# A change to a kernel

A Trainium2 kernel in raw Bass. Each change is traced through the code before it is run; then its result is given, and at the end why.

## The inputs

From the reference program:

~~~python
kernel_name = 'mk_macaron_d4_jaxref_r8_7e680e'
~~~

The reference program's inputs, by name, type and shape:

~~~text
L0_attn_x: float32 [4, 1024, 128]
L0_attn_Wq: float32 [128, 128]
L0_attn_Wk: float32 [128, 128]
L0_attn_Wv: float32 [128, 128]
L0_attn_Wfc: float32 [128, 128]
L0_ffn_router_w: float32 [8, 128]
L0_ffn_w1: float32 [8, 512, 128]
L0_ffn_b1: float32 [8, 512]
L0_ffn_w2: float32 [8, 128, 512]
L0_ffn_b2: float32 [8, 128]
L1_attn_w_qkv: float32 [128, 384]
L1_attn_w_out: float32 [128, 128]
L1_attn_b_out: float32 [128]
L1_ffn_w_gate: int32 [384, 128]
L1_ffn_w_up: int32 [384, 128]
L1_ffn_w_down: int32 [128, 384]
L2_attn_Wq: float32 [128, 128]
L2_attn_bq: float32 [128]
L2_attn_Wk: float32 [128, 128]
L2_attn_bk: float32 [128]
L2_attn_Wv: float32 [128, 128]
L2_attn_bv: float32 [128]
L2_attn_gamma: float32 []
L2_ffn_router_w: float32 [128, 8]
L2_ffn_router_b: float32 [8]
L2_ffn_w1: float32 [8, 128, 512]
L2_ffn_b1: float32 [8, 512]
L2_ffn_w2: float32 [8, 512, 128]
L2_ffn_b2: float32 [8, 128]
L3_attn_time_maa_x: float32 [128]
L3_attn_time_maa_w: float32 [128]
L3_attn_time_maa_k: float32 [128]
L3_attn_time_maa_v: float32 [128]
L3_attn_time_maa_r: float32 [128]
L3_attn_time_maa_g: float32 [128]
L3_attn_time_maa_w1: float32 [128, 160]
L3_attn_time_maa_w2: float32 [5, 32, 128]
L3_attn_time_decay: float32 [128]
L3_attn_time_decay_w1: float32 [128, 64]
L3_attn_time_decay_w2: float32 [64, 128]
L3_attn_time_faaaa: float32 [16, 8]
L3_attn_W_r: float32 [128, 128]
L3_attn_W_k: float32 [128, 128]
L3_attn_W_v: float32 [128, 128]
L3_attn_W_g: float32 [128, 128]
L3_attn_W_o: float32 [128, 128]
L3_attn_ln_gamma: float32 [128]
L3_attn_ln_beta: float32 [128]
L3_ffn_W_r: float32 [128, 128]
L3_ffn_W_k: float32 [128, 128]
L3_ffn_W_v: float32 [128, 128]
L3_ffn_mu_r: float32 [128]
L3_ffn_mu_k: float32 [128]
~~~

## The kernel

This version passes the check below. Parts that the changes do not touch are left out, as marked.

~~~python
from contextlib import ExitStack
import numpy as np
import concourse.bass as bass
import concourse.mybir as mybir
F32 = mybir.dt.float32
BF16 = mybir.dt.bfloat16
I32 = mybir.dt.int32
U32 = mybir.dt.uint32
ALU = mybir.AluOpType
ACT = mybir.ActivationFunctionType
AX = mybir.AxisListType
P = 128
B, S, D = 4, 1024, 128
T = B * S
CH = 512
TPC = CH // P
NCH = T // CH
E = 8
FF = 512
# ... lines 20 to 27 left out
ROWS = E * REGION
# ... lines 29 to 32 left out
def need(eng, sem, count):
    if isinstance(count, int) and count <= 0:
        return
    eng.wait_ge(sem, count)
def bcast(ap, shape):
    return ap.broadcast_to(shape)
def per_token(ap, n):
    return bcast(ap[:].rearrange("p (t a) -> p t a", a=1), [P, TPC, n])
class Chain:
    def __init__(self, eng, sem, start):
        self.eng, self.sem, self.count = eng, sem, start
    def then(self, ins):
        ins.then_inc(self.sem, 1)
        self.count = self.count + 1
    def wait(self):
        need(self.eng, self.sem, self.count)
# ... lines 49 to 66 left out
def open_net(nc, st, ins):
    n = Net()
    n.ins = ins
    def sb(name, shape, dt=F32):
        return st.enter_context(nc.sbuf_tensor(name, shape, dt))
# ... lines 72 to 109 left out
class Norm:
    def __init__(self, nc, st, net, tag, dest, route, across=False, settled=False, joint=False, deep=False):
        self.across, self.settled, self.joint = across, settled, joint
        def sb(name, shape, dt=F32):
            return st.enter_context(nc.sbuf_tensor(f"{tag}_norm_{name}", shape, dt))
# ... lines 115 to 132 left out
        self.xn = sb("xn", [P, XRING, TOPK, TPC, XCOLS] if route else [P, self.depth, CH])
# ... lines 134 to 147 left out
            self.over = sb("over", [P, E, NTT])
# ... lines 149 to 195 left out
    def apply(self, dve, c):
        nc = self.nc
        dve.wait_ge(self.rstd_ready, c + 1)
        if not self.settled:
            need(dve, self.xn_ready, c - self.depth + 1)
        nc.vector.scalar_tensor_tensor(self.small(self.shifts, c), self.small(self.mvs, c)[:, :, 0], -1.0,
                                       self.rstd_at(c), ALU.mult, ALU.mult).then_inc(self.shift_ready, 1)
    def spread(self, act, c):
        nc = self.nc
        act.wait_ge(self.shift_ready, c + 1)
        if self.route:
            need(act, self.turned, c - XRING + 1)
            need(act, self.scattered[c % XRING], 16 * TPC * TOPK * (c // XRING))
        elif not self.settled:
            need(act, self.turned, c - self.depth + 1)
        x, rows = self.view(self.net.x, c), self.turned_rows(c)
        for i in range(TPC):
            ins = nc.scalar.activation(rows[:, i, :], x[:, i, :], ACT.Identity, bias=self.small(self.shifts, c)[:, i:i + 1],
                                       scale=self.rstd_at(c)[:, i:i + 1])
        ins.then_inc(self.xn_ready, 1)
# ... lines 216 to 220 left out
        ins = self.nc.scalar.activation(rows[:, i, :], x[:, i, :], ACT.Identity,
                                        bias=self.small(self.shifts, c)[:, i:i + 1],
                                        scale=self.rstd_at(c)[:, i:i + 1])
        if i == TPC - 1:
            ins.then_inc(self.xn_ready, 1)
    def pick(self, dve, c, bias):
# ... lines 227 to 229 left out
        def first_of(logits, top, found, one):
# ... lines 231 to 334 left out
    def rstd_pow(self, pool, c):
        pool.wait_ge(self.var_ready, c + 1)
        if not self.settled:
            need(pool, self.xn_ready, c - self.depth + 1)
        self.nc.gpsimd.tensor_tensor(self.rstd_at(c), self.ve_at(c), self.net.nhalf[:],
                                     ALU.pow).then_inc(self.rstd_ready, 1)
# ... lines 341 to 365 left out
    def scatter(self, pool, c, tiles=range(TPC)):
        pool.wait_ge(self.placed, c + 1)
        pool.wait_ge(self.doubled, 2 * (c + 1))
        for i in tiles:
            for k in range(TOPK):
                n = self.tile_at(c, i) * TOPK + k
                self.nc.gpsimd.indirect_dma_start(
                    out=self.net.xs_rows, out_offset=bass.IndirectOffsetOnAxis(ap=self.net.pos[:, n:n + 1], axis=0),
                    in_=self.xn[:, c % XRING, k, i, :], in_offset=None).then_inc(self.scattered[c % XRING], 16)
# ... lines 375 to 377 left out
    def turn(self, pe, c):
# ... lines 379 to 381 left out
        xn = self.turned_rows(c)
# ... lines 383 to 414 left out
    def keep(self, act, c, spread=True):
# ... lines 416 to 418 left out
        if self.route:
            need(act, self.logits_ready, c)
            self.nc.scalar.activation(self.xs[:], self.tbank[:], ACT.Copy).then_inc(self.kept, 1)
            rows = self.xn[:, c % XRING]
            self.nc.scalar.activation(rows[:, 1, :, 0:D], rows[:, 0, :, 0:D], ACT.Copy).then_inc(self.doubled, 1)
            self.nc.scalar.activation(rows[:, :, :, D], self.view(self.net.back_row, c, TOPK).rearrange("p t k -> p k t"),
                                      ACT.Copy).then_inc(self.doubled, 1)
        else:
            self.nc.scalar.activation(self.view(self.dest, c), self.tbank[:].rearrange("p (t d) -> p t d", d=D),
                                      ACT.Copy).then_inc(self.kept, 1)
# ... lines 429 to 467 left out
    ins = net.ins
    return [(net.w1, ins[layer + "_w1"]), (net.bs, ins[layer + "_bs"]), (net.w2, ins[layer + "_w2"])]
def load_stage(nc, net, router):
    ins = net.ins
    with Scope(nc) as st:
        norm = Norm(nc, st, net, "ln0", net.xnT[0], True, joint=True)
# ... lines 474 to 478 left out
        first = [(net.ident, ins["ident"]), (net.rconst, ins["rconst"]), (net.L0_rw, ins["L0_rw"]), (net.tri, ins["tri"]),
# ... lines 480 to 514 left out
        def _(act):
            act.wait_ge(first_loaded, 16 * len(first))
# ... lines 517 to 543 left out
        def _(pe):
            pe.wait_ge(first_loaded, 16 * len(first))
# ... lines 546 to 558 left out
        def _(dve):
            dve.wait_ge(first_loaded, 16 * len(first))
# ... lines 561 to 580 left out
def moe_stage(nc, net, tag, layer, func, dest):
    with Scope(nc) as st:
        norm = Norm(nc, st, net, tag, dest, False) if dest is not None else None
        part = Part(nc, st, tag)
# ... lines 585 to 608 left out
        def _(sp):
            for i in range(SLOTS):
                if i % GROUP == 0:
                    first = slot_values(sp, net.slot_row, i, ROWS - P)
                need(sp, y_kept, i - RING + 1)
                sp.dma_start(xr[:, i % RING, :], net.xs_rows[bass.ds(first[i % GROUP], P), :]).then_inc(loaded[i % RING], 16)
# ... lines 615 to 624 left out
        def _(pe):
# ... lines 626 to 646 left out
            for s in range(SLOTS + 2):
# ... lines 648 to 652 left out
                if i >= 0:
                    if i % GROUP == 0:
                        first = slot_values(pe, net.slot_w, i, (E - 1) * FF)
# ... lines 656 to 659 left out
        def _(act):
            def prepare(i):
                need(act, hid_ready, i - WRING + 1)
                nc.scalar.activation(wr[:, i % WRING, :], w1[:, bass.ds(first[i % GROUP], FF)], ACT.Copy).then_inc(w_kept, 1)
                act.wait_ge(turned, i + 1)
                nc.scalar.activation(xT[:, i % 3, :], tbank[i % 2][:, 0:P], ACT.Copy).then_inc(xT_kept, 1)
            first = slot_values(act, net.slot_w, 0, (E - 1) * FF)
            prepare(0)
            prepare(1)
            for i in range(SLOTS):
                if i + 2 < SLOTS:
                    if (i + 2) % GROUP == 0:
                        first = slot_values(act, net.slot_w, i + 2, (E - 1) * FF)
# ... lines 673 to 688 left out
        def _(dve):
# ... lines 690 to 718 left out
            at = {}
# ... lines 720 to 746 left out
H = 16
HD = D // H
class Part:
    def __init__(self, nc, st, tag):
        self.nc, self.st, self.tag = nc, st, tag
    def sb(self, name, shape, dt=F32):
        return self.st.enter_context(self.nc.sbuf_tensor(f"{self.tag}_{name}", shape, dt))
# ... lines 754 to 758 left out
        part = Part(nc, st, tag + "_in")
        self.norm = Norm(nc, st, net, tag + "_in", dest, False, across=across, deep=bufs > 1)
        self.norm.tbank = bank
# ... lines 762 to 783 left out
def head_mix_stage(nc, net, tag, src, dest, router):
    with Scope(nc) as st:
        norm = Norm(nc, st, net, tag, dest, True)
        front = Returned(nc, st, net, tag, src, net.bank[6], bufs=1)
        part = Part(nc, st, tag)
# ... lines 789 to 793 left out
        top, den, rden = part.sb("top", [P, 2, H]), part.sb("den", [P, 2, H]), part.sb("rden", [P, 2, H])
# ... lines 795 to 799 left out
        qkv_bank, s_bank, m_bank, y_bank = net.bank[0:2], net.bank[2:4], net.bank[4:6], net.bank[6]
# ... lines 801 to 817 left out
        def _(pe):
# ... lines 819 to 825 left out
            def sum_scores(n):
# ... lines 827 to 831 left out
                ins.then_inc(s_ready, 1)
# ... lines 833 to 848 left out
            def project(c):
                pe.wait_ge(mixT_kept, c + 1)
                for i in range(TPC):
                    s = slice(i * P, (i + 1) * P)
                    ins = nc.tensor.matmul(y_bank[:, s], mixT[:, s], net.L0_wfc[:], start=True, stop=True)
                ins.then_inc(y_ready, 1)
# ... lines 855 to 887 left out
        def _(act):
            def keep(n):
                at = D if is_summed(n) else 2 * D
                act.wait_ge(qkv_ready, n + 1)
                need(act, mixed, n - KV + 1)
                nc.scalar.activation(kv[:, n % KV, :], qkv_bank[n % 2][:, at:at + 2 * D], ACT.Copy).then_inc(kv_kept, 1)
# ... lines 894 to 901 left out
            def keep_mix(c):
                need(act, y_ready, c)
                act.wait_ge(mix_turned, c + 1)
                nc.scalar.activation(mixT[:], y_bank[:], ACT.Copy).then_inc(mixT_kept, 1)
# ... lines 906 to 938 left out
        def _(pool):
            def times_values(n):
# ... lines 941 to 946 left out
                nc.gpsimd.tensor_tensor(prod_pv[:, a % 2, :].rearrange("p (t h d) -> p t h d", h=H, d=HD),
                                        bcast(p.rearrange("p t (h z) -> p t h z", z=1), shape),
                                        bcast(v.rearrange("p (t z) d -> p t z d", z=1), shape), ALU.mult).then_inc(pv_done, 1)
# ... lines 950 to 972 left out
        def _(dve):
            STEPS = 3
            chain = Chain(dve, own, 0)
            def times_keys(n):
                dve.wait_ge(kv_kept, n + 1)
                need(dve, s_ready, n - QK + 1)
                at = D if is_summed(n) else 0
                shape = [P, HD, H, H]
                q, k = grid(qkv_bank[n % 2][:, 0:D], H), grid(kv[:, n % KV, at:at + D], H)
                nc.vector.tensor_tensor(prod_qk[:, n % QK, :].rearrange("p (d h t) -> p d h t", h=H, t=H),
                                        bcast(q.rearrange("p d (h z) -> p d h z", z=1), shape),
                                        bcast(k.rearrange("p (d z) t -> p d z t", z=1), shape), ALU.mult).then_inc(qk_done, 1)
            def below_top(n):
                s = grid(s_bank[n % 2][:, 0:HH], H)
                dve.wait_ge(s_ready, n + 1)
                need(dve, logit_ready, n - 1)
                chain.then(nc.vector.tensor_reduce(top[:, n % 2, :], s, AX.X, ALU.max))
                chain.wait()
# ... lines 991 to 993 left out
            def share(n):
                dve.wait_ge(exp_ready, n + 1)
                chain.then(nc.vector.tensor_reduce(den[:, n % 2, :], grid(prob_of(n), H), AX.X, ALU.add))
                chain.wait()
                chain.then(nc.vector.reciprocal(rden[:, n % 2, :], den[:, n % 2, :]))
            def scale(n):
                c, i = divmod(n, TPC)
                need(dve, mix_turned, c - 1)
                chain.wait()
                nc.vector.tensor_tensor(grid(mixed_tiles[:, c % 2, i * P:(i + 1) * P], HD), grid(m_bank[n % 2][:, 0:D], HD),
                                        bcast(grid(rden[:, n % 2, :], 1), [P, H, HD]), ALU.mult).then_inc(mixed, 1)
# ... lines 1005 to 1010 left out
            def sum_values(n):
                chain.wait()
# ... lines 1013 to 1064 left out
def swiglu_stage(nc, net, tag, src, dest, router, preload=(), after_experts=False):
    with Scope(nc) as st:
        norm = Norm(nc, st, net, tag, dest, router is not None, joint=router is not None)
        router = router or Router()
        part = Part(nc, st, tag)
# ... lines 1070 to 1186 left out
        def _(dve):
# ... lines 1188 to 1197 left out
            def body(c, depth):
                before, gates = depth > 0, depth > 1 and norm.route
# ... lines 1200 to 1244 left out
HPB = S // CH
TPB = S // P
# ... lines 1247 to 1251 left out
GROUP_ROWS = P // 2
QRING = 4
HRING = 2 * QRING
LEAD = 2
MROWS = 3
VCOL = 32
HEADS_SUMMED = 3
SUM_COLS = HEADS_SUMMED * (HD + 1)
def slot(t, h, start, rows):
    at = (h // 2 % 2) * GROUP_ROWS + start
# ... lines 1262 to 1265 left out
        for at, count, p, step in runs:
# ... lines 1267 to 1269 left out
def rope_stage(nc, net, tag, src, q_parts, k_parts):
    with Scope(nc) as st:
        part = Part(nc, st, tag)
# ... lines 1273 to 1277 left out
        set_up, heads_clear, qk_ready, v_ready, turned = (
            part.sem(k) for k in ("set_up", "heads_clear", "qk_ready", "v_ready", "turned"))
# ... lines 1280 to 1282 left out
        stored = [part.sem(f"parts_stored{hf}") for hf in range(HPB)]
# ... lines 1284 to 1288 left out
        def _(sp):
            def body(c, b, hf):
# ... lines 1291 to 1298 left out
                if c >= HPB - 1 and c - HPB + 1 < HRING - 1:
                    load_head(net, sp, q_parts, k_parts, 0, c - HPB + 1)
            batches(sp, body)
            for hf in range(HPB):
                sp.wait_ge(stored[hf], 16 * 2 * NPART * B)
        @block.tensor
        def _(pe):
            def body(c, b, hf):
# ... lines 1307 to 1314 left out
                ins.then_inc(v_ready, 1)
            batches(pe, body)
        @block.scalar
        def _(act):
            def body(c, b, hf):
                need(act, stored[hf], 16 * 2 * NPART * b)
                for p in range(NPART):
                    for w in "qk":
                        act.wait_ge(part_in[w], c * NPART + p + 1)
                        nc.scalar.activation(split[w][:, hf, p, :], full[w][:, p, :], ACT.Copy).then_inc(part_out[w], 1)
                    if p == 0:
                        if c == 0:
                            act.wait_ge(set_up, 1)
                        act.wait_ge(v_ready, c + 1)
                        v = net.v1[:].rearrange("p t (h e) -> p t h e", e=HD + 1)[:, c * TPC:(c + 1) * TPC, :, 0:HD]
                        nc.scalar.activation(v, net.bank[4][:].rearrange("p (t h d) -> p t h d", h=H, d=HD),
                                             ACT.Copy).then_inc(v_kept, 1)
# ... lines 1332 to 1360 left out
                                            ALU.subtract).then_inc(part_in["q"], 1)
            batches(dve, body)
def attention_stage(nc, net, tag, dest, q_parts, k_parts, router):
    with Scope(nc) as st:
        assert router is None
        norm = Norm(nc, st, net, tag, dest, False)
        part = Part(nc, st, tag)
        RING = 5
        PAIRS = TPB // 2
        AHEAD = H - 2
        NMRING = 3
        SPANS = (3, 3, 3, 3, 2, 2)
# ... lines 1373 to 1379 stand in the diff
        rem = part.sb("m_rem", [P, 2, TPB])
# ... lines 1381 to 1387 stand in the diff
        o = part.sb("o", [P, 2, TPB, D])
        oT = part.sb("oT", [P, S])
# ... lines 1390 to 1398 stand in the diff
        first_of = [sum(SPANS[:g]) for g in range(len(SPANS))]
        def a_bank(n):
            return net.banks[:, 2 * (n % 2):2 * (n % 2) + 2, :]
        def s_bank(n):
            return net.bank[(4, 5, 7)[n % 3]]
        def span(h):
            g = max(g for g in range(len(SPANS)) if first_of[g] <= h)
            return g, h - first_of[g], SPANS[g]
        def opens(h):
            return span(h)[1] == 0
        def closes(h):
            g, at, size = span(h)
            return at == size - 1
        def closed(u):
            if u < 0:
                return 0
            b, h = divmod(u, H)
            return b * len(SPANS) + span(h)[0] + (1 if closes(h) else 0)
        def ahead(b, h):
            if h < H:
                return b, h
            return None if is_last(b, B) else (b + 1, h - H)
        def before(b, h):
            if h > 0:
                return b, h - 1
            return None if is_first(b) else (b - 1, H - 1)
        def chunk(b, hf):
            return b * HPB + hf
        def p_at(b, h, kt):
            return ((b * H + h) * TPB + kt) % RING
        a_place, s_place = {}, {("max", 0, 0): 0}
        for v in range(LEAD):
            for qt in range(TPB):
                a_place["row", *divmod(v, H), qt] = len(a_place)
        for u in range(UNITS):
            b, h = divmod(u, H)
            for kt in range(TPB):
                if u + LEAD < UNITS:
                    a_place["row", *divmod(u + LEAD, H), kt] = len(a_place)
                for hf in range(HPB):
# ... lines 1439 to 1446 stand in the diff
                    if h in (2, 3):
# ... lines 1448 to 1454 stand in the diff
            a_place["y", B - 1, hf] = len(a_place)
        for hf in range(HPB):
            s_place["xn", B - 1, hf] = len(s_place)
        @block.sync
        def _(sp):
            def rows(b, h):
                sp.wait_ge(s_used, s_place["max", b, h] + 1)
                for n in range(MROWS):
                    dst = slot(net.Q, h, KROWS + n, 1).rearrange("r (a t) -> r a t", t=P)
                    sp.dma_start(dst, mparts[n * TPB:(n + 1) * TPB, h % 2, :]).then_inc(m_rows[h % 2], 16)
            def body(b):
                for h in range(H):
                    rows(b, h)
                    fetched = ahead(b, h + HRING - 1)
                    if fetched:
                        last = before(b, h)
                        if last:
                            sp.wait_ge(s_ready, s_place["score", *last, TPB - 1, HPB - 1] + 1)
                        load_head(net, sp, q_parts, k_parts, *fetched)
            sp.dma_start(pv_sel[:], net.ins["pv_sel"]).then_inc(sel_loaded, 16)
# ... lines 1475 to 1479 left out
            for n in range(HRING):
                sp.wait_ge(loaded[n], 16 * NLOADS * B * H // HRING)
            for n in range(2):
                sp.wait_ge(m_rows[n], 16 * MROWS * B * H // 2)
        @block.tensor
        def _(pe):
            def take_a(n):
                need(pe, a_used, n - 1)
                return a_bank(n)
            def take_s(n):
                need(pe, s_used, n - 2)
                return s_bank(n)
            def big(b, h, qt, hf):
                if qt == 0 and hf == 0:
                    pe.wait_ge(loaded[h % HRING], (b * (H // HRING) + h // HRING + 1) * 16 * NLOADS)
                n = a_place["row", b, h, qt]
                out = take_a(n) if hf == 0 else a_bank(n)
                ins = nc.tensor.matmul(out[:, hf, :], slot(net.Q, h, 0, KROWS)[:, qt * P:(qt + 1) * P],
                                       slot(net.K, h, 0, KROWS)[:, hf * CH:(hf + 1) * CH], start=True, stop=True)
                if hf == HPB - 1:
                    ins.then_inc(a_ready, 1)
            def turn(b, h):
                v = b * H + h
                out = take_s(s_place["max", b, h])
                pe.wait_ge(nm_split, v + 1)
                nc.tensor.matmul(out[0:MCOLS, 0:P], mcols[:, v % NMRING].rearrange("p n q -> p (n q)"), ident16[:],
                                 start=True, stop=True).then_inc(s_ready, 1)
            def small(b, h, kt, hf):
                if kt == 0 and hf == 0:
                    pe.wait_ge(m_rows[h % 2], (b * (H // 2) + h // 2 + 1) * 16 * MROWS)
                out = take_s(s_place["score", b, h, kt, hf])
                nc.tensor.matmul(out[:], slot(net.K, h, 0, KROWS + MROWS)[:, kt * P:(kt + 1) * P],
                                 slot(net.Q, h, 0, KROWS + MROWS)[:, hf * CH:(hf + 1) * CH],
                                 start=True, stop=True).then_inc(s_ready, 1)
            def pv(row):
                unit, half = divmod(row, TPB)
                pair, half = divmod(half, 2)
                b, h = divmod(unit, H)
                if pair == 0 and half == 0:
                    pe.wait_ge(v_ready, unit + 1)
                    need(pe, sums_kept, closed(unit - 1))
                if half == 0:
                    pe.wait_ge(s_used, s_place["score", b, h, 2 * pair + 1, HPB - 1] + 1)
                cols = slice(half * CH // 2, (half + 1) * CH // 2)
                for odd in range(2):
                    kt = 2 * pair + odd
                    for hf in range(HPB):
                        at = (odd * HPB + hf) * VCOL
                        q = pT[:, p_at(b, h, kt), hf * CH:(hf + 1) * CH]
                        ins = nc.tensor.matmul(pv_bank[at:at + VCOL, cols], vb[:, h, kt, :], q[:, cols],
                                               start=(opens(h) and pair == 0 and half == 0), stop=(closes(h) and pair == PAIRS - 1),
# ... lines 1531 to 1550 stand in the diff
            def project(b, hf):
                out = take_a(a_place["y", b, hf])
                pe.wait_ge(s_used, s_place["o", b, hf] + 1)
                for i in range(TPC):
                    t = slice(hf * CH + i * P, hf * CH + (i + 1) * P)
                    ins = nc.tensor.matmul(out[:, 0, i * P:(i + 1) * P], oT[:, t], net.L1_wout[:], start=True, stop=True)
                ins.then_inc(a_ready, 1)
            def turn_norm(b, hf):
                out = take_s(s_place["xn", b, hf])
                pe.wait_ge(norm.xn_ready, chunk(b, hf) + 1)
                rows = norm.turned_rows(chunk(b, hf))
                for i in range(TPC):
                    ins = nc.tensor.transpose(out[:, i * P:(i + 1) * P], rows[:, i, :], net.ident[:])
                ins.then_inc(s_ready, 1)
            def end_of_sequence(b, h):
                if h in (0, 1):
                    turn_o(b, h)
                if h in (2, 3):
                    project(b, h - 2)
                if h in (5, 7):
                    turn_norm(b, h // 7)
            def body(b):
                if is_first(b):
                    for h in range(LEAD):
                        for qt in range(TPB):
                            for hf in range(HPB):
                                big(b, h, qt, hf)
                            if h == 1 and qt == 3:
                                turn(b, 0)
                for h in range(H):
                    fetched, last, turned = ahead(b, h + LEAD), before(b, h), ahead(b, h + 1)
                    for kt in range(TPB):
                        for hf in range(HPB):
                            if fetched:
                                big(*fetched, kt, hf)
                            small(b, h, kt, hf)
                        if kt == TURN_AT and turned:
# ... lines 1588 to 1601 stand in the diff
        def _(act):
            def exp(b, h, kt):
                need(act, pv_step, ((b * H + h) * TPB + kt - RING) // 2 + 1)
                for hf in range(HPB):
                    n = s_place["score", b, h, kt, hf]
                    act.wait_ge(s_ready, n + 1)
                    nc.scalar.activation(pT[:, p_at(b, h, kt), hf * CH:(hf + 1) * CH], s_bank(n), ACT.Exp,
                                         scale=HD ** -0.5).then_inc(s_used, 1)
            def keep_max(b, h):
                n = s_place["max", b, h]
                need(act, m_rows[h % 2], (b * (H // 2) + h // 2) * 16 * MROWS)
                act.wait_ge(s_ready, n + 1)
                nc.scalar.activation(mparts[:, h % 2, :], s_bank(n)[0:MCOLS, 0:P], ACT.Copy).then_inc(s_used, 1)
            def evacuate(b, h):
                done = closed(b * H + h)
# ... lines 1617 to 1624 stand in the diff
                    act.wait_ge(a_ready, a_place["y", b - 1, hf] + 1)
                act.wait_ge(s_ready, n + 1)
                nc.scalar.activation(oT[:, hf * CH:(hf + 1) * CH], s_bank(n), ACT.Copy).then_inc(s_used, 1)
            def keep_norm(b, hf):
                n = s_place["xn", b, hf]
                act.wait_ge(s_ready, n + 1)
                nc.scalar.activation(norm.view(dest, chunk(b, hf)), s_bank(n).rearrange("p (t d) -> p t d", d=D),
                                     ACT.Copy).then_inc(s_used, 1)
            def spread(b, hf, i):
                c = chunk(b, hf)
                if i == 0:
                    act.wait_ge(norm.shift_ready, c + 1)
                    if c > 0:
                        act.wait_ge(s_ready, s_place["xn", *divmod(c - 1, HPB)] + 1)
                rows, x = norm.turned_rows(c), norm.view(net.x, c)
                ins = nc.scalar.activation(rows[:, i, :], x[:, i, :], ACT.Identity, bias=norm.small(norm.shifts, c)[:, i:i + 1],
                                           scale=norm.rstd_at(c)[:, i:i + 1])
                if i == TPC - 1:
                    ins.then_inc(norm.xn_ready, 1)
            def end_of_sequence(b, h, kt):
                if kt == END_AT and h in (0, 1):
                    keep_o(b, h)
                if kt >= 4 and h in (4, 6):
                    spread(b, h // 6, kt - 4)
                if kt == END_AT and h in (5, 7):
                    keep_norm(b, h // 7)
            def body(b):
                if is_first(b):
                    keep_max(b, 0)
                for h in range(H):
                    last, turned = before(b, h), ahead(b, h + 1)
                    for kt in range(TPB):
                        exp(b, h, kt)
                        if kt == TURN_AT and turned:
# ... lines 1659 to 1668 stand in the diff
        @block.gpsimd
        def _(pool):
            def split_max(b, h):
                v = b * H + h
                steps = Chain(pool, split_step, 4 * v)
                parts, left = mcols[:, v % NMRING], nm[:, v % NMRING, :]
                if v >= NMRING:
                    pool.wait_ge(s_ready, s_place["max", *divmod(v - NMRING, H)] + 1)
                pool.wait_ge(a_used, a_place["row", b, h, TPB - 1] + 1)
                for n in range(MROWS - 1):
                    steps.then(nc.gpsimd.tensor_copy(parts[:, n, :], left))
                    steps.wait()
                    steps.then(nc.gpsimd.tensor_tensor(rem[:, n, :], left, parts[:, n, :], ALU.subtract))
# ... lines 1682 to 1687 stand in the diff
                                      net.v1[:, bass.ds(b * TPB, TPB), h * (HD + 1):(h + 1) * (HD + 1)]).then_inc(v_ready, 1)
            def end_of_sequence(b, h):
                if h in (2, 3):
                    add_bias(b, h - 2)
                if h in (3, 5):
                    norm.rstd_pow(pool, chunk(b, h // 5))
            def add_bias(b, hf):
                c = chunk(b, hf)
                x3 = net.x[:, bass.ds(c * CH, CH)].rearrange("p (t d) -> p t d", d=D)
                b_out = bcast(net.L1_bout[:].rearrange("p (a d) -> p a d", a=1), [P, TPC, D])
                pool.wait_ge(a_used, a_place["y", b, hf] + 1)
                nc.gpsimd.tensor_tensor(x3, x3, b_out, ALU.add).then_inc(norm.x_whole, 1)
            def body(b):
                if is_first(b):
                    nc.gpsimd.tensor_copy(ident16[:], net.ident[:])
                    nc.gpsimd.memset(vb[:], 0.0).then_inc(v_clear, 1)
                    pool.wait_ge(v_clear, 1)
                    for h in range(LEAD):
                        copy_v(b, h)
                    split_max(b, 0)
                    for h in range(LEAD, AHEAD):
                        copy_v(b, h)
# ... lines 1710 to 1723 stand in the diff
        def _(dve):
            def largest(b, h, qt):
                v, n = b * H + h, a_place["row", b, h, qt]
                if qt == 0:
                    need(dve, nm_split, v - NMRING + 1)
# ... lines 1729 to 1751 stand in the diff
                    x = net.x[:, bass.ds(c * CH, CH)]
                    dve.wait_ge(a_ready, n + 1)
                    nc.vector.tensor_tensor(x, x, a_bank(n)[:, 0, :], ALU.add).then_inc(a_used, 1)
                if qt == 2 and h in (3, 4):
                    c = chunk(b, h - 3)
                    dve.wait_ge(norm.x_whole, c + 1)
                    norm.stats(dve, c)
                if qt == 1 and h in (4, 6):
                    norm.apply(dve, chunk(b, h // 6))
            def body(b):
                if is_first(b):
                    for h in range(LEAD):
                        for qt in range(TPB):
                            largest(b, h, qt)
                for h in range(H):
                    fetched, last = ahead(b, h + LEAD), before(b, h)
# ... lines 1768 to 1779 stand in the diff
NEXP = 8
PW = 2 * P + 2
DEN_EPS = 1e-6
class Powers:
    def __init__(self, nc, net, part):
        self.nc, self.net = nc, net
        self.gamma = part.sb("gamma", [P, NEXP])
        self.bits, self.nbits = part.sb("bits", [P, NEXP, PW]), part.sb("nbits", [P, NEXP, PW])
        self.causal, self.factor = part.sb("causal", [P, P]), part.sb("factor", [P, PW])
        self.loaded, self.step = part.sem("power_loads"), part.sem("power_step")
    def load(self, sp):
        ins = self.net.ins
        for t, src in ((self.bits[:], ins["bits"]), (self.nbits[:], ins["nbits"]), (self.causal[:], ins["causal"]),
# ... lines 1793 to 1795 left out
    def squares(self, dve):
        step = Chain(dve, self.step, 0)
        dve.wait_ge(self.loaded, 64)
        step.then(self.nc.vector.memset(self.net.power[:], 1.0))
        for k in range(1, NEXP):
            before = self.gamma[:, k - 1:k]
            step.then(self.nc.vector.tensor_tensor(self.gamma[:, k:k + 1], before, before, ALU.mult))
            step.wait()
    def raise_bit(self, dve, k):
        power = self.net.power
        step = Chain(dve, self.step, NEXP + 2 * k)
# ... lines 1807 to 1811 left out
    def mask(self, dve):
        w_decay = self.net.power[:, 0:P]
        step = Chain(dve, self.step, 3 * NEXP)
        step.wait()
        step.then(self.nc.vector.tensor_tensor(w_decay, w_decay, self.causal[:], ALU.mult))
def decay_stage(nc, net, tag, src, dest, router):
    with Scope(nc) as st:
        norm = Norm(nc, st, net, tag, dest, True, across=True, joint=True)
        part = Part(nc, st, tag)
        W1 = D + 1
        power = net.power
        qT, kT, qd, kd = (part.sb(k, [P, 2, B, P]) for k in ("qT", "kT", "qd", "kd"))
        kb, aT = part.sb("kb", [P, B, D]), part.sb("aT", [P, B, P])
        v1, state = part.sb("v1", [P, 2, B, W1]), part.sb("state", [P, 2, B, W1])
        den, rden, y = part.sb("den", [P, B]), part.sb("rden", [P, B]), part.sb("y", [P, B, D])
        set_up, qk_ready, kv_ready, qk_kept, kv_biased, weighted, a_ready, at_ready = (
            part.sem(k) for k in ("set_up", "qk_ready", "kv_ready", "qk_kept", "kv_biased", "weighted", "a_ready", "at_ready"))
# ... lines 1829 to 1841 left out
        def _(pe):
# ... lines 1843 to 1847 left out
            def rows(n):
                need(pe, kv_biased, n)
                need(pe, carried, 2 * n)
                for b in range(B):
# ... lines 1852 to 1854 left out
            def scores(n):
# ... lines 1856 to 1860 left out
                ins.then_inc(a_ready, 1)
# ... lines 1862 to 1867 left out
            def sums(n):
# ... lines 1869 to 1933 left out
        def _(dve):
# ... lines 1935 to 1951 left out
            def decay(n):
                dve.wait_ge(a_ready, n + 1)
# ... lines 1954 to 1963 left out
            def divide(n):
# ... lines 1965 to 1967 left out
                for m in range(2):
                    sums = num_bank[m][:, 0:2 * W1].rearrange("p (b e) -> p b e", b=2)
# ... lines 1970 to 1974 left out
                for m in range(2):
                    sums = num_bank[m][:, 0:2 * W1].rearrange("p (b e) -> p b e", b=2)
# ... lines 1977 to 2009 left out
def rwkv_ffn_stage(nc, net, tag, src, dest, weights, out=None):
    with Scope(nc) as st:
        norm = Norm(nc, st, net, tag, dest, False) if dest is not None else None
        part = Part(nc, st, tag)
# ... lines 2014 to 2036 left out
        def _(pe):
            def keys(c):
# ... lines 2039 to 2047 left out
                pe.wait_ge(late_kept, c // HPB + 1)
                for i in range(TPC):
                    at = c * CH + i * P
                    before = late[:, c // HPB % 2, :] if begins and i == 0 else src[:, at - 1:at + P - 1]
# ... lines 2052 to 2073 left out
        def _(act):
            def first_tile_late(c):
# ... lines 2076 to 2079 left out
                nc.scalar.activation(late[:, c // HPB % 2, 1:P], src[:, c * CH:c * CH + P - 1], ACT.Copy).then_inc(late_kept, 1)
# ... lines 2081 to 2156 left out
NMIX = 5
# ... lines 2158 to 2165 left out
        self.W = {k: part.sb(f"W{k}", [P, D]) for k in ("r", "k", "v", "g", "o", "blockones", "center", "blockmean")}
# ... lines 2167 to 2178 left out
    def wait(self, eng):
        eng.wait_ge(self.loads, 16 * len(self.mats))
def time_mix_stage(nc, net, tag, src, dest, weights):
    with Scope(nc) as st:
        norm = Norm(nc, st, net, tag, dest, False)
        part = Part(nc, st, tag)
        W, K, V, R, G = range(NMIX)
# ... lines 2186 to 2203 left out
        k_ready, r_ready, v_ready, g_ready = (part.sem(f"{k}_ready") for k in "krvg")
# ... lines 2205 to 2220 left out
        def _(pe):
# ... lines 2222 to 2228 left out
            def mix(c, f):
                pe.wait_ge(m_kept, 2 * c + (1 if f in (W, K) else 2))
# ... lines 2231 to 2238 left out
            def decay_hidden(c):
                pe.wait_ge(mixed, NMIX * c + W + 1)
                need(pe, kv_done, scans(c, 0))
                nc.tensor.matmul(w_bank[0:TD, :], dw1[:], xm[:, W, :], start=True, stop=True).then_inc(w1_ready, 1)
# ... lines 2243 to 2275 left out
            def project(c):
                pe.wait_ge(yg_ready, c + 1)
                for i in range(TPC):
                    t = slice(i * P, (i + 1) * P)
                    ins = nc.tensor.matmul(out_bank[:, t], yg[:, t], W_["o"][:], start=True, stop=True)
                ins.then_inc(out_ready, 1)
# ... lines 2282 to 2284 left out
            for c in range(NCH):
                last = c - 1
# ... lines 2287 to 2323 left out
        def _(act):
# ... lines 2325 to 2341 left out
            def keep(c, dst, bank, ready, kept):
                act.wait_ge(ready, c + 1)
                nc.scalar.activation(dst[:], bank[:], ACT.Copy).then_inc(kept, 1)
            def squares(c):
                act.wait_ge(yc_ready, c + 1)
                nc.scalar.activation(yc[:], y_bank[:], ACT.Copy).then_inc(yc_kept, 1)
# ... lines 2348 to 2364 left out
            for c in range(NCH):
                last = c - 1
# ... lines 2367 to 2406 left out
        def _(dve):
            weights.wait(dve)
            chain = Chain(dve, own, 0)
            def tokens(c):
                return src[:, c * CH:(c + 1) * CH]
            def first_mix(c):
# ... lines 2413 to 2420 left out
                chain.wait()
                nc.vector.scalar_tensor_tensor(x3[:], xx[:], vec["maa_x"], cur, ALU.mult, ALU.add).then_inc(x3_ready, 1)
            def mix(c, f):
# ... lines 2424 to 2428 left out
                chain.wait()
# ... lines 2430 to 2441 left out
            def step(c, j):
# ... lines 2443 to 2446 left out
                if j == 0:
                    dve.wait_ge(wd_ready, c + 1)
                    chain.wait()
# ... lines 2450 to 2474 left out
            for c in range(NCH):
                last = c - 1
# ... lines 2477 to 2508 left out
        part = Part(nc, st, tag)
# ... lines 2510 to 2518 left out
def build(nc, ins, out):
    with Scope(nc) as st:
# ... lines 2521 to 2542 left out
        for n, stage in enumerate(stages[:STAGES]):
            if n == 5:
                tables.close()
            if n == 9:
                experts.close()
                last = TimeMixWeights(nc, net, Part(nc, st.enter_context(Scope(nc)), "mix3"))
# ... lines 2549 to 2631 left out
    arrays, ins = {}, {}
    for name, a in lay_out(inputs).items():
        arrays[f"in_{name}"] = np.ascontiguousarray(a)
        ins[name] = nc.dram_tensor(f"in_{name}", list(a.shape), mybir.dt.from_np(a.dtype), kind="ExternalInput").ap()
# ... lines 2636 to 2639 left out
~~~

## The check

Each version is built for the chip and then run in the instruction-level simulator with its race detector on. The run must end, and the outputs must be finite and agree with the reference within bounds. A version can fail by a data race, a semaphore race, a deadlock, NaN or inf, wrong values, a read of memory that it has not written, or a refusal by the build. The simulator fills memory that was never written with NaN and refuses most reads of bytes that still belong to an earlier tile.

## Change 1, to the kernel above

~~~diff
--- before.py
+++ after.py
@@ -1373,7 +1373,7 @@
         V1 = HD + 1
         UNITS = B * H
         MCOLS = MROWS * TPB
-        TURN_AT, GATHER_AT, END_AT = 4, 4, 6
+        TURN_AT, GATHER_AT, END_AT = 4, (4, 5), 6
         PV_LAG = 3
         pT = part.sb("pT", [P, RING, S])
         nm = part.sb("nm", [P, NMRING, TPB])
@@ -1381,7 +1381,10 @@
         mcols = part.sb("m_cols", [P, NMRING, MROWS, TPB], BF16)
         ident16 = part.sb("ident16", [P, P], BF16)
         mparts = part.sb("m_parts", [MCOLS, 2, P], BF16)
-        rd = part.sb("rden", [P, 2, TPB, HEADS_SUMMED])
+        INVERT_AT = GATHER_AT[-1] + 2
+        rd = part.sb("rden", [P, TPB, HEADS_SUMMED])
+        TILES_PART, SUMS_W = TPC // len(GATHER_AT), HPB * SUM_COLS
+        gathered = part.sb("gathered", [P, len(GATHER_AT), TILES_PART * SUMS_W])
         vb = part.sb("vb", [P, H, TPB, VCOL])
         sums = part.sb("sums", [P, CH])
         pv_sel = part.sb("pv_sel", [P, HPB * SUM_COLS])
@@ -1390,9 +1393,9 @@
         loaded = net.heads_loaded
         m_rows = [part.sem(f"m_rows{n}") for n in range(2)]
         experts = part.sem("experts_loaded")
-        (sel_loaded, v_clear, v_ready, a_ready, a_used, nm_split, split_step, s_ready, s_used, pv_step, sums_kept,
+        (sel_loaded, inverted, v_clear, v_ready, a_ready, a_used, nm_split, split_step, s_ready, s_used, pv_step, sums_kept,
          over_step, y_added) = (part.sem(k) for k in (
-             "sel_loaded", "v_clear", "v_ready", "a_ready", "a_used", "nm_split", "split_step", "s_ready", "s_used",
+             "sel_loaded", "inverted", "v_clear", "v_ready", "a_ready", "a_used", "nm_split", "split_step", "s_ready", "s_used",
              "pv_step", "sums_kept", "over_step", "y_added"))
         pv_bank = net.bank[6]
         block = st.block()
@@ -1439,8 +1442,8 @@
                     s_place["score", b, h, kt, hf] = len(s_place)
                 if kt == TURN_AT and u + 1 < UNITS:
                     s_place["max", *divmod(u + 1, H)] = len(s_place)
-                if kt == GATHER_AT and u > 0 and closes((u - 1) % H):
-                    a_place["sums", *divmod(u - 1, H)] = len(a_place)
+                if kt in GATHER_AT and u > 0 and closes((u - 1) % H):
+                    s_place["sums", *divmod(u - 1, H), GATHER_AT.index(kt)] = len(s_place)
                 if kt == END_AT and b > 0:
                     if h in (0, 1):
                         s_place["o", b - 1, h] = len(s_place)
@@ -1448,7 +1451,8 @@
                         a_place["y", b - 1, h - 2] = len(a_place)
                     if h in (5, 7):
                         s_place["xn", b - 1, h // 7] = len(s_place)
-        a_place["sums", B - 1, H - 1] = len(a_place)
+        for part_no in range(len(GATHER_AT)):
+            s_place["sums", B - 1, H - 1, part_no] = len(s_place)
         for hf in range(HPB):
             s_place["o", B - 1, hf] = len(s_place)
         for hf in range(HPB):
@@ -1531,20 +1535,20 @@
                                                skip_group_check=True)
                 if half == 1:
                     ins.then_inc(pv_step, 1)
-            def gather(b, h):
+            def gather(b, h, part_no):
                 done = closed(b * H + h)
-                if done == 1:
+                if done == 1 and part_no == 0:
                     pe.wait_ge(sel_loaded, 16)
                 pe.wait_ge(sums_kept, done)
-                out = take_a(a_place["sums", b, h])
-                W = HPB * SUM_COLS
-                for i in range(TPC):
-                    ins = nc.tensor.matmul(out[:, 0, i * W:(i + 1) * W], sums[:, i * P:(i + 1) * P],
+                out = take_s(s_place["sums", b, h, part_no])
+                for j in range(TILES_PART):
+                    i = part_no * TILES_PART + j
+                    ins = nc.tensor.matmul(out[:, j * SUMS_W:(j + 1) * SUMS_W], sums[:, i * P:(i + 1) * P],
                                            pv_sel[:], start=True, stop=True)
-                ins.then_inc(a_ready, 1)
+                ins.then_inc(s_ready, 1)
             def turn_o(b, hf):
                 out = take_s(s_place["o", b, hf])
-                pe.wait_ge(a_used, a_place["sums", b, H - 1] + 1)
+                pe.wait_ge(over_step, (b + 1) * len(SPANS))
                 for i in range(TPC):
                     ins = nc.tensor.transpose(out[:, i * P:(i + 1) * P], o[:, b % 2, i * HPB + hf, :], net.ident[:])
                 ins.then_inc(s_ready, 1)
@@ -1588,14 +1592,15 @@
                             turn(*turned)
                         if (b * H + h) * TPB + kt >= PV_LAG:
                             pv((b * H + h) * TPB + kt - PV_LAG)
-                        if kt == GATHER_AT and last and closes(last[1]):
-                            gather(*last)
+                        if kt in GATHER_AT and last and closes(last[1]):
+                            gather(*last, GATHER_AT.index(kt))
                         if kt == END_AT and not is_first(b):
                             end_of_sequence(b - 1, h)
             every_sequence(body)
             for row in range(UNITS * TPB - PV_LAG, UNITS * TPB):
                 pv(row)
-            gather(B - 1, H - 1)
+            for part_no in range(len(GATHER_AT)):
+                gather(B - 1, H - 1, part_no)
             for h in range(H):
                 end_of_sequence(B - 1, h)
         @block.scalar
@@ -1617,8 +1622,14 @@
                 act.wait_ge(pv_step, (b * H + h + 1) * PAIRS)
                 if done > 1:
                     u = b * H + h - span(h)[2]
-                    act.wait_ge(a_ready, a_place["sums", *divmod(u, H)] + 1)
+                    act.wait_ge(s_ready, s_place["sums", *divmod(u, H), len(GATHER_AT) - 1] + 1)
                 nc.scalar.activation(sums[:], pv_bank[:], ACT.Copy).then_inc(sums_kept, 1)
+            def keep_sums(b, h, part_no):
+                n = s_place["sums", b, h, part_no]
+                need(act, over_step, closed(b * H + h) - 1)
+                act.wait_ge(s_ready, n + 1)
+                nc.scalar.activation(gathered[:, part_no, :], s_bank(n)[:, 0:TILES_PART * SUMS_W],
+                                     ACT.Copy).then_inc(s_used, 1)
             def keep_o(b, hf):
                 n = s_place["o", b, hf]
                 if b > 0:
@@ -1659,10 +1670,14 @@
                             keep_max(*turned)
                         if kt == PV_LAG - 1 and last and closes(last[1]):
                             evacuate(*last)
+                        if kt in GATHER_AT and last and closes(last[1]):
+                            keep_sums(*last, GATHER_AT.index(kt))
                         if not is_first(b):
                             end_of_sequence(b - 1, h, kt)
             every_sequence(body)
             evacuate(B - 1, H - 1)
+            for part_no in range(len(GATHER_AT)):
+                keep_sums(B - 1, H - 1, part_no)
             for h in range(H):
                 for kt in range(TPB):
                     end_of_sequence(B - 1, h, kt)
@@ -1682,6 +1697,16 @@
                     steps.wait()
                     left = rem[:, n, :]
                 nc.gpsimd.tensor_copy(parts[:, MROWS - 1, :], left).then_inc(nm_split, 1)
+            def over(b, h):
+                g, at, size = span(h)
+                pool.wait_ge(inverted, closed(b * H + h))
+                if g == 0 and b > 1:
+                    pool.wait_ge(s_ready, s_place["o", b - 2, HPB - 1] + 1)
+                pv = gathered[:].rearrange("p a (t s e) -> p (a t) s e", s=HEADS_SUMMED, e=V1)[:, :, 0:size]
+                first = first_of[g] * HD
+                nc.gpsimd.tensor_tensor(o[:, b % 2, :, first:first + size * HD].rearrange("p t (s d) -> p t s d", d=HD),
+                                        pv[:, :, :, 0:HD], bcast(rd[:, :, 0:size].rearrange("p t (s a) -> p t s a", a=1),
+                                                                     [P, TPB, size, HD]), ALU.mult).then_inc(over_step, 1)
             def copy_v(b, h):
                 need(pool, pv_step, ((b - 1) * H + h + 1) * PAIRS)
                 nc.gpsimd.tensor_copy(vb[:, h, :, span(h)[1] * V1:(span(h)[1] + 1) * V1],
@@ -1710,14 +1735,17 @@
                     for h in range(1, LEAD - 1):
                         split_max(b, h)
                 for h in range(H):
-                    done, copied = ahead(b, h + LEAD - 1), ahead(b, h + AHEAD)
+                    done, copied, last = ahead(b, h + LEAD - 1), ahead(b, h + AHEAD), before(b, h)
                     if done:
                         split_max(*done)
+                    if last and closes(last[1]):
+                        over(*last)
                     if not is_first(b):
                         end_of_sequence(b - 1, h)
                     if copied:
                         copy_v(*copied)
             every_sequence(body)
+            over(B - 1, H - 1)
             for h in range(H):
                 end_of_sequence(B - 1, h)
         @block.vector
@@ -1729,23 +1757,12 @@
                 dve.wait_ge(a_ready, n + 1)
                 nc.vector.tensor_reduce(nm[:, v % NMRING, qt:qt + 1], a_bank(n).rearrange("p a t -> p (a t)"), AX.X, ALU.max,
                                         negate=True).then_inc(a_used, 1)
-            def over(b, h):
-                g, at, size = span(h)
-                n = a_place["sums", b, h]
-                chain = Chain(dve, over_step, closed(b * H + h) - 1)
-                dve.wait_ge(a_ready, n + 1)
-                if g == 0 and b > 1:
-                    dve.wait_ge(s_ready, s_place["o", b - 2, HPB - 1] + 1)
-                pv = a_bank(n)[:, 0, 0:TPC * HPB * SUM_COLS].rearrange(
-                    "p (t s e) -> p t s e", s=HEADS_SUMMED, e=V1)[:, :, 0:size]
-                rden = rd[:, g % 2, :, 0:size]
-                chain.then(nc.vector.reciprocal(rden, pv[:, :, :, HD]))
-                chain.wait()
-                first = first_of[g] * HD
-                nc.vector.tensor_tensor(o[:, b % 2, :, first:first + size * HD].rearrange("p t (s d) -> p t s d", d=HD),
-                                        pv[:, :, :, 0:HD],
-                                        bcast(rden.rearrange("p t (s a) -> p t s a", a=1), [P, TPB, size, HD]),
-                                        ALU.mult).then_inc(a_used, 1)
+            def invert(b, h):
+                size, done = span(h)[2], closed(b * H + h)
+                need(dve, over_step, done - 1)
+                dve.wait_ge(s_used, s_place["sums", b, h, len(GATHER_AT) - 1] + 1)
+                pv = gathered[:].rearrange("p a (t s e) -> p (a t) s e", s=HEADS_SUMMED, e=V1)[:, :, 0:size]
+                nc.vector.reciprocal(rd[:, :, 0:size], pv[:, :, :, HD]).then_inc(inverted, 1)
             def end_of_sequence(b, h, qt):
                 if qt == END_AT and h in (2, 3):
                     c, n = chunk(b, h - 2), a_place["y", b, h - 2]
@@ -1768,12 +1785,12 @@
                     for qt in range(TPB):
                         if fetched:
                             largest(*fetched, qt)
-                        if qt == GATHER_AT and last and closes(last[1]):
-                            over(*last)
+                        if qt == INVERT_AT and last and closes(last[1]):
+                            invert(*last)
                         if not is_first(b):
                             end_of_sequence(b - 1, h, qt)
             every_sequence(body)
-            over(B - 1, H - 1)
+            invert(B - 1, H - 1)
             for h in range(H):
                 for qt in range(TPB):
                     end_of_sequence(B - 1, h, qt)
~~~

### Trace

**Step 1. The diff, hunk by hunk.**
- Constants: `GATHER_AT` becomes `(4, 5)`; `END_AT` stays 6.
- `INVERT_AT = GATHER_AT[-1] + 2`. `rd` loses its ring of two; `gathered` is new, `[P, 2, TILES_PART * SUMS_W]`.
- Semaphore `inverted` is added.
- Places: "sums" moves from `a_place` (two double banks) to `s_place` (banks 4, 5, 7), two per closed group, with two more at the tail.
- PE: `gather` has two parts, into `take_s`, incrementing `s_ready`. `turn_o` waits on `over_step`, no longer on `a_used`.
- ACT: `evacuate` waits on `s_ready`. New `keep_sums` copies PSUM to `gathered` and increments `s_used`.
- Pool: new `over` multiplies `gathered` by `rd` into `o` and increments `over_step`.
- DVE: `over` is removed, along with its `a_ready` and o(b-2) waits. `invert` writes `rd` and increments `inverted`, at qt 7.

**Step 2. Shapes and legality.** `TILES_PART` = 4 / 2 = 2. `SUM_COLS` = 3 * 9 = 27, so `SUMS_W` = 54. Each part is 108 fp32, 432 bytes, inside one 2 KiB bank. `gathered` is [P, 2, 108]. The view "p a (t s e) -> p (a t) s e" gives t = 108 / 27 = 4, hence 8 rows of stride 27, and 108 = 4 * 27 lets a and t merge. Row order is tile i, then hf, which matches `o[:, b % 2, i * HPB + hf, :]`. Pool reads only SBUF (`gathered`, `rd`); the Trainium skill's PSUM page bars GpSimd from PSUM, and no PSUM operand appears in `over`. SBUF grows by 864 bytes less 96, which is small.

**Step 3. Do the s ring places match the order on PE and ACT?** At kt 4 the place order is scores, "max", "sums" part 0. PE issues `small`, `turn`, `pv`, `gather(...,0)`. ACT runs `exp`, `keep_max`, `keep_sums(...,0)`. At kt 5 part 1 follows the scores on both, and END_AT entries come at kt 6. At the tail the places are sums 0, sums 1, o 0, o 1, xn 0, xn 1, and PE and ACT follow the same order. All `s_used` increments in the printed lines come from ACT, so `take_s(n)` with `need(pe, s_used, n - 2)` covers the user of place n-3. The orders agree.

**Step 4. Is the a ring still consistent?** `a_place` now holds only "row" and "y". PE increments `a_ready` in `big` at hf 1 and in `project`; DVE increments `a_used` in `largest` and in the y add. Each place has one of each, in order, so `a_ready` is exactly the number of places issued.

**Step 5. Can `sums`, `gathered` or `rd` be overwritten early?** `evacuate` waits for `s_ready` of part 1 of the previous closing head: for h = 5, u = b*H + 5 - 3, head 2, which is correct. `keep_sums` has `need(act, over_step, closed(b * H + h) - 1)`, so the previous `over` has read `gathered`. That `over` itself waited on `inverted`, so DVE has read it too. `invert` has `need(dve, over_step, done - 1)` for `rd`. These lines close the three reuses.

**Step 6. Where does `over` run?** `SPANS` (3,3,3,3,2,2) gives closing heads 2, 5, 8, 11, 13, 15. The call `over(*last)` therefore comes in iterations h = 3, 6, 9, 12, 14 and, for head 15, in h = 0 of the next sequence. Within b = 0, take h = 3. ACT fills `gathered` at kt 4 and 5. DVE runs `largest(0, 5, 7)`, then `invert(0, 2)` at qt 7, then Pool runs `over(0, 2)`. PE has no wait on `over_step` here. PE's next need of Pool is `turn` of head 5 at kt 4 of h = 4, wanting `nm_split` >= 6. Pool reaches `split_max(0, 5)` after `over(0, 2)`, which needs DVE's qt 7 of h = 3 and so PE's `big(0, 5, 7, 1)`, issued at kt 7 of h = 3. That is earlier than the turn, so b = 0 runs through.

**Step 7. The boundary into b = 1: does `turn_o` get its count?** PE at b = 1, h = 0, kt = `END_AT` = 6 calls `end_of_sequence(0, 0)`, then `turn_o(0, 0)`, with `pe.wait_ge(over_step, (b + 1) * len(SPANS))`, that is `over_step` >= 6. By the end of the b = 0 iterations, closing heads 2, 5, 8, 11, 13 have given 5. The sixth is `over(0, 15)`, in Pool's b = 1, h = 0 iteration, and it begins with `pool.wait_ge(inverted, closed(15))` = 6.

**Step 8. Who gives `inverted` = 6?** Only DVE's `invert(0, 15)`. The loop calls it at b = 1, h = 0 under `if qt == INVERT_AT`, with `INVERT_AT` = 5 + 2 = 7. Just before it, in that same qt 7, stands `largest(*fetched, qt)` with `fetched` = (1, 2). Its line is `dve.wait_ge(a_ready, n + 1)` for n = `a_place["row", 1, 2, 7]`.

**Step 9. Has PE given that `a_ready`?** The increment comes from `big(1, 2, 7, 1)`, which PE issues in the kt = 7 trip of h = 0. PE's `end_of_sequence` is in the kt = 6 trip, ahead of it. At the `turn_o` wait PE has issued rows up to (1, 2, 6), so `a_ready` equals that place plus one; row (1, 2, 7) is the next place, as "y" enters only at h 2 and 3. The count is exactly one short. The cycle: PE waits for Pool's `over_step` 6; Pool waits for DVE's `inverted` 6; DVE waits for PE's `a_ready` of row 7; PE cannot pass its own earlier wait.

**Step 10. Does anything break the cycle?** `over_step` is incremented only by Pool's `over` in the printed lines, and the removed DVE chain no longer adds to it. Matmuls start in program order, and a later `big` cannot pass a blocked PE wait. The removed version waited on `a_used` for work DVE did at qt 4, before kt 6; that margin is gone. The body of `every_sequence` is left out, but the `not is_first(b)` branch applies at b = 1 however the loop is emitted.

**Step 11. Other boundary places.** `add_bias(b-1, 1)` and `rstd_pow` in Pool's h = 3 wait behind `over` at DVE's qt 7, and DVE needs them only at h = 4, qt 1 and 2, so no second cycle arises. `over` for g = 0 and b > 1 keeps the o(b-2) wait.

**Step 12. Weighing.** Buffer reuse and ring orders close. The three-engine cycle at b = 1, h = 0 depends on no timing and is met on every schedule, with nothing failing before it in the traced lines. The forecast is a deadlock.

Verdict before the run: it deadlocks (chance of passing: 3 in 100).

### Result

The version deadlocked.

~~~text
DeadlockException: Deadlock detected!
simulate(): machine quiescent with 41 timeline(s) still parked — deadlock:
  core 0 I-18577: parked on SemWait { wait: SyncWait { sync_type: semaphore, id: 119, ant_name: Some("attn1_s_ready"), wait_mode: sem_ge_imm, wait_value: Some(303), wait_reg: None }, receive_overhead_ns: 0 }
  core 0 I-20807: parked on SemWait { wait: SyncWait { sync_type: semaphore, id: 123, ant_name: Some("attn1_over_step"), wait_mode: sem_ge_imm, wait_value: Some(6), wait_reg: None }, receive_overhead_ns: 29 }
  core 0 I-26494: parked on SemWait { wait: SyncWait { sync_type: semaphore, id: 119, ant_name: Some("attn1_s_ready"), wait_mode: sem_ge_imm, wait_value: Some(301), wait_reg: None }, receive_overhead_ns: 8 }
  core 0 I-29018: parked on SemWait { wait: SyncWait { s
~~~

## Trying a fix

Steps 7 to 9 found this fault: `attn1_over_step` parked at 6 is PE's `turn_o(0, 0)`; Pool needs `inverted` 6, which DVE gives only at qt 7. The repair must put `invert` ahead of any row PE issues after `END_AT`: qt 6 is after the gathers.

~~~diff
--- before.py
+++ after.py
@@ -1382,5 +1382,5 @@
         ident16 = part.sb("ident16", [P, P], BF16)
         mparts = part.sb("m_parts", [MCOLS, 2, P], BF16)
-        INVERT_AT = GATHER_AT[-1] + 2
+        INVERT_AT = GATHER_AT[-1] + 1
         rd = part.sb("rden", [P, TPB, HEADS_SUMMED])
         TILES_PART, SUMS_W = TPC // len(GATHER_AT), HPB * SUM_COLS
~~~

At qt 6 DVE needs only row (1, 2, 6), which PE issues before `turn_o`, and part 1 of the sums, which ACT keeps at kt 5. `invert(0, 15)` and `over(0, 15)` can then run, so `over_step` reaches 6. No semaphore count, place or buffer changes. At h = 3 the y add follows `invert` on DVE without a new cycle. The remaining risk is a race or wrong value in the new path that the deadlock hid. Chance of passing: 90 in 100.

The patched version passed the check.

The run confirms that the patch cures the cycle in the simulator; no chip ran it. It keeps the whole change and gives up one trip of slack: DVE's `largest` at qt 7 now stands behind `invert`. "must put `invert` ahead" is too strong, since a later `turn_o` could also break the cycle. "needs only row (1, 2, 6)" and part 1 omits `need(dve, over_step, done - 1)`, here 5, already given.

## Why change 1 failed

The rule comes from the code: an instruction that stands behind a wait on its own engine cannot supply what that wait depends on, directly or through other engines. Before the change `turn_o` waited on `a_used` for DVE work done at qt 4, before kt 6. The Trainium skill's page on debugging hangs lists unsatisfiable semaphore waits as a cause, so a chip would hang too (not run).

The trace in hindsight. The forecast was right, and by the real cause. Steps 7 to 9 decided it. The message confirms the PE end; the Pool and DVE ends are not in its printed part and rest on the code, and the pass of the patched version, which moves only `INVERT_AT`, bears them out.

One side remark is false. Step 9 says "y" "enters only at h 2 and 3", but the last sequence's two "y" places are appended after the loops. At b = 1, h = 0 nothing changes.

Step 10 leans on the left-out body of `every_sequence` and says so. The result settles that doubt, and also step 6's claim that b = 0 runs through, since PE reached the wait for 6.

To carry over. When work that another engine waits for is moved to a later point of a shared loop trip, check at each waiter whether the producer must first pass a wait fed by instructions that stand behind the waiter. Compare the loop positions, here kt 6 against qt 7, at sequence boundaries too.
